# A change to a kernel

A Trainium2 kernel in raw Bass. Each change is traced through the code before it is run; then its result is given, and at the end why.

## The inputs

From the reference program:

~~~python
kernel_name = 'mk_adaln_ffn_d1_seqx_r2_1dd338'
~~~

The reference program's inputs, by name, type and shape:

~~~text
x: float32 [4, 1024, 512]
cond_512: float32 [4, 256]
L0_cond_W: float32 [1536, 512]
L0_cond_b: float32 [512]
L0_ffn_w1: float32 [2048, 512]
L0_ffn_b1: float32 [2048]
L0_ffn_w2: float32 [512, 2048]
L0_ffn_b2: float32 [512]
~~~

## The kernel

This version passes the check below. Parts that the changes do not touch are left out, as marked.

~~~python
from contextlib import ExitStack
import concourse.bass as bass
from concourse import mybir
ALU = mybir.AluOpType
ACT = mybir.ActivationFunctionType
AX = mybir.AxisListType
F32 = mybir.dt.float32
F32R = mybir.dt.float32r
F16 = mybir.dt.float16
I32 = mybir.dt.int32
I16 = mybir.dt.int16
I8 = mybir.dt.int8
U8 = mybir.dt.uint8
P = 128
TB = 512
# ... lines 16 to 21 stand in the diff
    B, S, D = x.shape
    C = cond.shape[1]
    F = w1.shape[0]
    T = B * S
    NB = T // TB
    KD = D // P
    FT = F // P
    TJ = TB // P
    KC = 2 * KD
    CK = C // P
    Q = P // 4
    SLOTS = NB // 2
    FQ = FT // 4
    WC = 4 * D
    HALF = TB // 2
    HB = FT * TB
# ... lines 38 to 42 left out
    x_blocks = x.rearrange("b s d -> (b s) d").rearrange("(n j p) d -> n p j d", p=P, j=TJ)
    x_squares = x.rearrange("b s d -> (b s) d").rearrange("(n q i) (c e) -> n c i q e", q=TQ, i=R, c=CG)
    out_blocks = out.rearrange("b s d -> (b s) d").rearrange("(n j p) d -> n p j d", p=P, j=TJ)
    cw_turned = cond_w.rearrange("(g p k) o -> g p k o", p=P, k=KD)
# ... lines 47 to 53 stand in the diff
            return stack.enter_context(nc.sbuf_tensor(name, shape, dt))
        def sem(name):
            return ctx.enter_context(nc.semaphore(name))
# ... lines 57 to 64 left out
        bias1 = sb("bias1", [P, KD, B])
        bias1_inv = sb("bias1_inv", [P, KD, B])
# ... lines 67 to 69 left out
        s_in_inv = sb("s_in_inv", [P, 1])
# ... lines 71 to 78 stand in the diff
        qb1 = sb("qb1", [P, FT])
# ... lines 80 to 84 left out
        s_h_inv = sb("s_h_inv", [P, 1])
# ... lines 86 to 92 stand in the diff
        pool_q = sb("pool_q", [P, 2 * WC])
        with ExitStack() as first:
            x_in = sb("x_in", [P, 2, TJ * D], F32, first)
            x_hi = sb("x_hi", [P, 2, KD, TB], F32R, first)
# ... lines 97 to 99 left out
        hidden = sb("hidden", [P, SLOTS * HB])
        raw = hidden[:, 2 * HB:4 * HB]
# ... lines 102 to 104 left out
        w_steps = pool_r[:, 3 * KD * D:3 * KD * D + WC // 4].bitcast(I8)
        w_h = [pool_r[:, 3 * KD * D + WC // 4:3 * KD * D + WC // 4 + WC // 2].bitcast(F16),
                pool_r[:, WC // 2:WC].bitcast(F16)]
        rows = pool_r[:, 15 * WC // 4:4 * WC]
        cond_rows = rows[0:B, 0:C].rearrange("b (k p) -> b k p", k=CK)
        condb_rows = rows[0:KD, C:C + P]
# ... lines 111 to 117 stand in the diff
        WS = [quarters[:, i] for i in range(4)]
        def x_quarters(m):
# ... lines 120 to 126 stand in the diff
        PAIRS = [(2, 2, 3), (4, 0, 1), (6, 2, 3)]
        last_tiles_at = [(n, ft) for f in (2, 1) for ft in (FG - f, FT - f) for n in (NB - 2, NB - 1)]
# ... lines 129 to 140 stand in the diff
        R1, R2, R5 = (bank[0], bank[3], bank[6]), (bank[1], bank[4]), (bank[2], bank[5], bank[7])
        x0_landed = [sem(f"x0_landed{j}") for j in range(TJ)]
# ... lines 143 to 151 left out
        dve_step = sem("dve_step")
# ... lines 153 to 163 left out
        w_h_ready = sem("w_h_ready")
        w_turned = [sem("w_turned0"), sem("w_turned1")]
# ... lines 166 to 168 left out
        bias_done = sem("bias_done")
# ... lines 170 to 172 left out
        last_peaked = sem("last_peaked")
# ... lines 174 to 188 stand in the diff
        p_done = {i: sem(f"p{i}_done") for i in (1, 2, 3, 4, 5, 6, 7)}
# ... lines 190 to 196 left out
        h_done = sem("h_done")
        h_taken = sem("h_taken")
        spilled = [sem("spilled0"), sem("spilled1")]
# ... lines 200 to 212 stand in the diff
                      R2[g % 2]]
# ... lines 214 to 219 stand in the diff
            def load_x(n, par):
# ... lines 221 to 223 left out
            def load_chunk(c):
                landed = w_landed[c % 2] if c < NB - 1 else last_w_landed
                if c < KD:
                    sp.dma_start(w_rows[c].rearrange("p (j d) -> p j d", j=4), w1_chunks[c]).then_inc(landed, 16)
                else:
                    sp.dma_start(w_rows[c], w2_chunks[c - KD]).then_inc(landed, 16)
            for j in range(TJ):
                sp.dma_start(x_in[:, 0, j * D:(j + 1) * D], x_blocks[0, :, j, :]).then_inc(x0_landed[j], 16)
            for k in range(1, KD):
                sp.dma_start(cw_in[:, k, :], cw_turned[0, :, k, :]).then_inc(cw_landed[k], 16)
# ... lines 234 to 240 stand in the diff
                    dst = w1_t[:, 4 * c:4 * c + 4, :, :].rearrange("p f k q -> p (f k) q")
                else:
                    dst = w2_t[:, :, (c - KD) * P:(c - KD + 1) * P]
                sp.dma_start_transpose(dst, w_hs[c]).then_inc(w_turned[c % 2], 16)
# ... lines 245 to 248 left out
            for n in range(1, NB - 1):
# ... lines 250 to 260 left out
                if n < NB - 2:
                    sp.wait_ge(w_steps_ready, 4 * n)
# ... lines 263 to 275 stand in the diff
            for n in range(2):
# ... lines 277 to 282 stand in the diff
                sp.wait_ge(c11_taken, 4 * (half + 1))
# ... lines 284 to 290 left out
            def load_xres(i):
                sp.dma_start(x_res[:, i * WC:(i + 1) * WC].rearrange("p (j d) -> p j d", d=D), x_blocks[i + SLOTS]
                             ).then_inc(xres_landed[i % 2], 16)
            sp.wait_ge(p_done[4], 2 * FG)
            load_xres(0)
            sp.wait_ge(xres_landed[0], 16)
            load_xres(2)
            sp.wait_ge(h_done, 2 * FT + 8)
            load_xres(1)
            sp.wait_ge(xres_landed[1], 16)
# ... lines 301 to 337 stand in the diff
        @block.gpsimd
        def _(pool):
            pool.memset(ident[:, :], 0.0).then_inc(zeroed, 1)
            pool.memset(ident_h[:, :], 0.0).then_inc(zeroed, 1)
            pool.wait_ge(zeroed, 2)
# ... lines 343 to 353 stand in the diff
                ins.then_inc(pool_step, 1)
                pool.wait_ge(pool_step, done[0])
            def sum_w(f):
                at = slice(2 * f, 2 * f + 2)
                step(pool.tensor_tensor(WS[0][:, at], W21[:, at], W22[:, at], ALU.add))
                step(pool.tensor_tensor(WS[1][:, at], WS[0][:, at], W11[:, at], ALU.subtract))
                pool.tensor_tensor(WS[2][:, at], W11[:, at], W21[:, at], ALU.subtract).then_inc(ws_ready, 1)
                pool.tensor_tensor(WS[3][:, at], W12[:, at], WS[1][:, at], ALU.subtract).then_inc(ws_ready, 1)
# ... lines 362 to 368 left out
            for par in range(2):
                pool.wait_ge(w_turned[par], 16 * KD // 2)
            pool.wait_ge(w_steps_ready, 4 * (NB - 1))
            pool.wait_ge(act_q_ready, 1)
            sum_w(0)
            sum_w(1)
            pool.wait_ge(act_q_ready, 3)
            pool.wait_ge(first_act_ready, KD + 1)
# ... lines 377 to 392 stand in the diff
            def keep_warm(products, moving, free_bank):
# ... lines 394 to 403 left out
            def relation(n, ot):
                pe.wait_ge(rel_taken, KD * (n - 1) + ot + 1)
                for k in range(KD):
                    if ot == 0:
                        pe.wait_ge(lo_ready, KD * n + k + 1)
                    for w, v in ((cw_hi, x_hi), (cw_hi, x_lo), (cw_lo, x_hi)):
                        mm = product(n, k, ot, w, v)
                mm.then_inc(rel_done, 1)
            keep_warm(26, ident_h[:, :], REL[0])
            for j in range(TJ):
                pe.wait_ge(x0_landed[j], 16)
                for k in range(KD):
                    mm = turned_by_pe(j, k)
# ... lines 417 to 495 left out
            for k in range(1, KD):
                pe.wait_ge(first_act_ready, k + 2)
                for ft in range(BANKS):
                    mm = pe.matmul(bank[ft][:, :], w1_t[:, ft, k, :], act_q[:, k * TB:(k + 1) * TB],
# ... lines 500 to 504 left out
            pe.wait_ge(act_q_ready, 1)
            for ft in range(FT):
                product1(1, ft)
            def part(i, G, w, v, to, start=False):
                for k in range(HK):
                    mm = pe.matmul(to[:, :], w[:, G % FG, k, :], v[:, k * TB:(k + 1) * TB],
                                   start=(start and k == 0), stop=(k == HK - 1),
                                   skip_group_check=not start)
                mm.then_inc(p_done[i], 1)
            def old_tile(b):
                return BANKS + FT + BANKS + b + 1
# ... lines 516 to 528 stand in the diff
                    pe.wait_ge(c21_taken, G - 2)
                part(1, G, W11, x11, R1[G % 3], start=True)
            def part2(G):
                _, _, x21, _ = x_quarters(PAIRS[G // FG][0])
# ... lines 533 to 537 left out
            def part5(G):
                pe.wait_ge(xs_ready, G // FG + 1)
# ... lines 540 to 569 left out
            def plain_tile(n, ft, to):
                for k in range(KD):
                    mm = pe.matmul(to[:, :], w1_t[:, ft, k, :], act_q[:, (n * KD + k) * TB:(n * KD + k + 1) * TB],
# ... lines 573 to 595 left out
            pe.wait_ge(c12_taken, GROUPS)
            for par in range(2):
                pe.wait_ge(w_turned[par], 16 * NB // 2)
            keep_warm(6, w2_t[:, 0, :], R5[0])
# ... lines 600 to 638 stand in the diff
            def take_hi(n, k):
                act.wait_ge(x_turned, KD * n + k + 1)
                act.activation(x_hi[:, n % 2, k, :], XT[k][:, :] if n == 0 else x_t[:, k, :],
                               ACT.Copy, accum_out=xsum[:, n * KD + k:n * KD + k + 1]).then_inc(hi_ready, 1)
            def round_w(c):
                act.wait_ge(winv_ready, c + 1)
                act.wait_ge(w_h_ready, c)
                for j in range(4):
                    t = 0 if c >= KD else j
                    act.activation(w_steps[:, j * D:(j + 1) * D], w_rows[c][:, j * D:(j + 1) * D], ACT.Copy,
                                   scale=winv[:, c % 2 + c // (NB - 1), t:t + 1]).then_inc(w_steps_ready, 1)
            def cast_w(c):
                act.wait_ge(w_steps_ready, 4 * (c + 1))
                if c == NB - 1:
# ... lines 653 to 659 stand in the diff
            act.dma_start(b1_rows, b1.rearrange("(k p) -> k p", p=P)).then_inc(rows_landed, 16)
            for k in range(KD):
                act.wait_ge(cw_landed[k], 16)
                act.activation(cw_hi[:, k, :], cw_in[:, k, :], ACT.Copy).then_inc(cw_hi_ready, 1)
# ... lines 664 to 674 left out
            act.activation(raw[:, (NB * KD - 1) * TB:NB * KD * TB], REL[KD - 1][:, :], ACT.Copy).then_inc(last_taken, 1)
# ... lines 676 to 696 stand in the diff
                act.wait_ge(p_done[1], G + 1)
                act.activation(hidden_tile(PAIRS[G // FG][1], G % FG), R1[G % 3][:, :], ACT.Identity,
                               bias=qb1[:, G % FG:G % FG + 1]).then_inc(p1_kept, 1)
            def keep_x(G):
                act.wait_ge(p_done[6], G + 1)
                act.activation(hidden_tile(PAIRS[G // FG][2], G % FG), R1[G % 3][:, :], ACT.Identity,
                               bias=qb1[:, G % FG:G % FG + 1]).then_inc(x_kept, 1)
            def keep5(G):
# ... lines 705 to 711 stand in the diff
                    for par in range(2):
                        act.wait_ge(spilled[par], 16 + 16 * FQ * (G // FG))
                if G >= 1:
                    keep_x(G - 1)
# ... lines 716 to 751 stand in the diff
            def step(ins):
                done[0] += 1
                ins.then_inc(dve_step, 1)
                dve.wait_ge(dve_step, done[0])
            def mark(ins):
                done[0] += 1
                ins.then_inc(dve_step, 1)
                return done[0]
# ... lines 760 to 778 left out
            def scale_w(n):
                w2_rows = n >= KD
                cols = 1 if w2_rows else 4
# ... lines 782 to 788 left out
                step(dve.tensor_scalar(wmax[:, par, 0:cols], wmax[:, par, 0:cols], EPS, 1.0 / 127.0,
                                       ALU.max, ALU.mult))
# ... lines 791 to 798 stand in the diff
                dve.wait_ge(cols_turned, 1)
# ... lines 800 to 838 left out
            dve.wait_ge(bias_done, 1)
            dve.tensor_copy(bias_parts, XT[0][:, :]).then_inc(parts_ready, 1)
            take_relation(n, 0)
            scale_w(NB - 1)
            take_relation(n, 1)
# ... lines 844 to 850 stand in the diff
                                        condb_col[:, k:k + 1], None, ALU.add)
            step(ins)
# ... lines 853 to 858 left out
            def scale_of(count, scale, inverse, ready):
                dve.wait_ge(top_spread, count)
                all_tops = XT[0][:, 0:P]
                step(dve.tensor_scalar(all_tops, all_tops, 1.0 / 255.0, EPS / 255.0, ALU.mult, ALU.max,
# ... lines 863 to 868 stand in the diff
            scale_of(1, s_in, s_in_inv, s_in_known)
# ... lines 870 to 879 stand in the diff
                if i == 1:
                    dve.tensor_scalar(bias1_inv[:, :, :], bias1[:, :, :], s_in_inv[:, 0:1], None, ALU.mult
                                      ).then_inc(s_in_ready, 1)
            def rounded(value, as_int, kept):
                step(dve.tensor_copy(as_int, value))
                step(dve.tensor_scalar(kept, value, -INT_EDGE, INT_EDGE, ALU.max, ALU.min))
                step(dve.tensor_tensor(value, value, kept, ALU.subtract))
                step(dve.tensor_tensor(value, value, as_int, ALU.add))
            step(dve.tensor_scalar(s1[:, :], sw1[:, :], s_in[:, 0:1], None, ALU.mult))
# ... lines 889 to 914 stand in the diff
                                         accum_out=hmax[:, ft:ft + 1]).then_inc(taken, 1)
            def take11(G):
                dve.wait_ge(p_done[2], G + 1)
                dve.wait_ge(p1_kept, G + 1)
                add_tile(PAIRS[G // FG][1], G % FG, R2[G % 2], c11_taken)
            def take12(G):
                dve.wait_ge(p_done[3], G + 1)
                dve.wait_ge(x_kept, G + 1)
                add_tile(PAIRS[G // FG][2], G % FG, R5[G % 3], c12_taken)
            def take22(G):
                dve.wait_ge(p_done[7], G + 1)
                dve.wait_ge(p5_kept, G + 1)
                add_tile(PAIRS[G // FG][2], FG + G % FG, R1[G % 3], c22_taken)
            def take21(G):
# ... lines 929 to 935 stand in the diff
                        dve.wait_ge(spilled[par], 16 + 16 * FQ * (G // FG))
# ... lines 937 to 941 left out
                if G >= FG:
                    dve.wait_ge(c12_taken, G - FG + 1)
                take11(G)
                if G >= 1:
                    if G > FG:
                        dve.wait_ge(c21_taken, G - FG)
# ... lines 948 to 951 left out
            for i, (n, ft, y_bank) in enumerate(last_tiles):
# ... lines 953 to 962 left out
                if i == 7:
                    dve.wait_ge(h_taken, BANKS + 2 * FT + 7)
                    dve.wait_ge(c12_taken, GROUPS)
                    dve.wait_ge(c21_taken, GROUPS)
                    step(dve.tensor_tensor(htop[:, :], hmax[:, :], s1[:, :], ALU.mult))
                    step(dve.tensor_reduce(col[:, :], htop[:, :], AX.X, ALU.max))
                dve.wait_ge(h_done, 2 * FT + i + 1)
                if i % 2 == 1:
                    dve.wait_ge(h_taken, BANKS + 2 * FT + i)
                take_tile((n - SLOTS) * HB + ft * TB, y_bank, ft, h_taken)
            dve.wait_ge(h_taken, BANKS + 2 * FT + 8)
            dve.tensor_scalar(col[:, :], hmax[:, FT - 1:FT], s1[:, FT - 1:FT], col[:, 0:1], ALU.mult, ALU.max
# ... lines 975 to 1053 stand in the diff
    import numpy as _np
    import concourse.bacc as _bacc
# ... lines 1056 to 1068 left out
~~~

## The check

Each version is built for the chip and then run in the instruction-level simulator with its race detector on. The run must end, and the outputs must be finite and agree with the reference within bounds. A version can fail by a data race, a semaphore race, a deadlock, NaN or inf, wrong values, a read of memory that it has not written, or a refusal by the build. The simulator fills memory that was never written with NaN and refuses most reads of bytes that still belong to an earlier tile. The race detector takes semaphore waits and drains, with what follows from them, as order. Queue order serves between TensorE's matmuls and transposes, except in the row-tile case below; on another engine it does not order a compute instruction's write after an earlier compute instruction's read, whatever the distance. It also counts as data races, when nothing orders them, two engines on one PSUM bank and 32-partition quadrant, reads included; two matmuls from different row tiles of one tiling mode into one bank and quadrant; and two Pool instructions in which different Q7 cores both read or both write the same 16 partitions, the cores being counted from each operand's start partition. A wait on an engine's compute instruction covers its earlier compute instructions. Most reads of SBUF or PSUM bytes last written under another tensor's name are refused, padding included.

## Change 1, to the kernel above

~~~diff
--- before.py
+++ after.py
@@ -16,6 +16,8 @@
 EPS = 1e-8
 LOWEST = -3.0e38
 INT_EDGE = 2.0 ** 31
+OFFSET = 1024.0
+OFFSET_PAIR = 2.0 ** 73 * (1.0 + 25600.0 / 2 ** 23)
 BANKS = 8
 CONDB_AT, B1_AT = 64, 128
 def adaln_quantized_ffn(nc, x, cond, cond_w, cond_b, w1, b1, w2, b2, out):
@@ -47,7 +49,7 @@
     cw_rows = cond_w.rearrange("(k p) o -> p k o", p=P)
     w1_chunks = w1.rearrange("(c j p) d -> c p j d", p=P, j=4)
     w2_chunks = w2.rearrange("(c p) f -> c p f", p=P)
-    end_rows = nc.dram_tensor("end_rows", [2 * D], F32, kind="Internal").ap()
+    end_rows = nc.dram_tensor("end_rows", [3 * D], F32, kind="Internal").ap()
     spill = nc.dram_tensor("hidden_spill", [SLOTS, P, HB], F32, kind="Internal").ap()
     with ExitStack() as ctx:
         def sb(name, shape, dt=F32, stack=ctx):
@@ -71,8 +73,10 @@
         wmax = sb("wmax", [P, 2, 4])
         winv = sb("winv", [P, 3, 4])
         sw1 = sb("sw1", [P, FT])
-        ends = sb("ends", [P, 2, KD])
-        sw2, b2_units = ends[:, 0, :], ends[:, 1, :]
+        ends = sb("ends", [P, 3, KD])
+        sw2, b2_units, off2 = ends[:, 0, :], ends[:, 1, :], ends[:, 2, :]
+        w1_sum = sb("w1_sum", [P, FT])
+        w2_sum = sb("w2_sum", [P, KD])
         sw2_inv = sb("sw2_inv", [P, KD])
         s1 = sb("s1", [P, FT])
         s1_inv = sb("s1_inv", [P, FT])
@@ -86,7 +90,7 @@
         s_quant = sb("s_quant", [P, FT])
         ends_b = sb("ends_b", [P, 2 * D])
         s2_b, b2_b = ends_b[:, 0:D], ends_b[:, D:2 * D]
-        steps = sb("steps", [P, 2, 4, TB], I16)
+        steps = sb("steps", [P, 2, 4, TB], F16)
         w1_t = sb("w1_t", [P, FT, KD, P], F16)
         w2_t = sb("w2_t", [P, FT, D], F16)
         pool_r = sb("pool_r", [P, NB * 1024])
@@ -111,7 +115,7 @@
         b1_rows = rows[0:FT, C + P:C + 2 * P]
         bias_in = rows[:, 0:(KD + CK) * Q].rearrange("p (k q) -> p k q", q=Q)
         act_q = pool_r[:, :].bitcast(F16)
-        act_i = pool_r[:, :].bitcast(I16)
+        act_low = pool_r[:, :].bitcast(U8).rearrange("p (e two) -> p e two", two=2)[:, :, 0]
         FG, HK = FT // 2, KD // 2
         quarters = pool_q[:, :].bitcast(F16).rearrange("p (s f k q) -> p s f k q", s=4, f=FG, k=HK)
         W11, W12, W21, W22 = (w1_t[:, f * FG:(f + 1) * FG, k * HK:(k + 1) * HK, :] for f in range(2) for k in range(2))
@@ -120,7 +124,7 @@
             halves = act_q[:, m * KD * TB:(m + 2) * KD * TB].rearrange("p (n h c) -> p n h c", n=2, h=2)
             return halves[:, 0, 0], halves[:, 1, 0], halves[:, 0, 1], halves[:, 1, 1]
         QT = HK * TB
-        steps_h = steps[:, :, :, :].bitcast(F16).rearrange("p a b t -> p (a b t)")
+        steps_h = steps[:, :, :, :].rearrange("p a b t -> p (a b t)")
         XS = [[act_q[:, 3 * KD * TB:3 * KD * TB + QT]] + [steps_h[:, i * QT:(i + 1) * QT] for i in range(1, 4)],
               [act_q[:, i * QT:(i + 1) * QT] for i in range(4)],
               [act_q[:, (4 + i) * QT:(5 + i) * QT] for i in range(4)]]
@@ -129,12 +133,15 @@
         GROUPS = FG * len(PAIRS) - 2
         x_res = pool_r
         w_in = pool_q[:, :].rearrange("p (b c) -> p b c", b=2)
-        hid_q = [w1_t[:, :, :, :].rearrange("p f k q -> p f (k q)"),
-                 pool_q[:, :].bitcast(F16).rearrange("p (f t) -> p f t", t=TB)]
+        hid_q = [pool_q[:, :].bitcast(F16).rearrange("p (f t) -> p f t", t=TB),
+                 w1_t[:, :, :, :].rearrange("p f k q -> p f (k q)")]
+        hid_words = [pool_q[:, :], w1_t[:, :, :, :].rearrange("p f k q -> p (f k q)").bitcast(F32)]
+        hid_low = [words.bitcast(U8).rearrange("p (f t two) -> p f t two", t=TB, two=2)[:, :, :, 0]
+                   for words in hid_words]
         bias_parts = steps[:, 0, 0:2, :].bitcast(F32).rearrange("p a b -> p (a b)")
+        off2_b = bias_parts
         w_rows = [w_in[:, c % 2, :] for c in range(NB - 1)] + [x_in[:, 0, :]]
         w_hs = [w_h[c % 2] for c in range(NB - 1)] + [x_in[:, 1, WC // 2:WC].bitcast(F16)]
-        steps_u8 = steps[:, :, :, :].bitcast(U8).rearrange("p a b t -> p (a b t)")
         bank = [ctx.enter_context(nc.psum_tensor(f"bank{i}", [P, 512], F32)) for i in range(BANKS)]
         XT = bank[0:4]
         REL = bank[4:8]
@@ -174,15 +181,16 @@
         last_taken = sem("last_taken")
         s_in_known = sem("s_in_known")
         s_in_ready = sem("s_in_ready")
-        act_steps_ready = sem("act_steps_ready")
         qb_ready = sem("qb_ready")
         first_act_ready = sem("first_act_ready")
         s_h_ready = sem("s_h_ready")
+        act_filled = sem("act_filled")
+        hid_filled = sem("hid_filled")
+        consts_ready = sem("consts_ready")
         act_q_ready = sem("act_q_ready")
         ends_ready = sem("ends_ready")
         ends_out = sem("ends_out")
         ends_landed = sem("ends_landed")
-        act_q_late = sem("act_q_late")
         ws_ready = sem("ws_ready")
         xs_ready = sem("xs_ready")
         pool_step = sem("pool_step")
@@ -200,13 +208,10 @@
         reloaded = [sem("reloaded0"), sem("reloaded1")]
         xres_landed = [sem("xres_landed0"), sem("xres_landed1")]
         s_quant_ready = sem("s_quant_ready")
-        steps_ready = sem("steps_ready")
-        first_steps_ready = sem("first_steps_ready")
         first_hid_ready = sem("first_hid_ready")
         hid_ready = sem("hid_ready")
         y_done = sem("y_done")
         y_taken = sem("y_taken")
-        sums_ready = sem("sums_ready")
         stored = [sem("stored0"), sem("stored1")]
         g = GROUPS
         last_banks = [R1[g % 3], R2[g % 2], R5[g % 3], R2[(g - 1) % 2], R1[(g - 2) % 3], R5[(g - 2) % 3], R1[g % 3],
@@ -214,6 +219,8 @@
         last_tiles = [(n, ft, to) for (n, ft), to in zip(last_tiles_at, last_banks)]
         last_pieces = [(j, bank[TJ + j], slice(0, D)) for j in range(TJ - 1)]
         last_pieces += [(TJ - 1, bank[BANKS - 1], slice(0, D // 2)), (TJ - 1, bank[0], slice(D // 2, D))]
+        def tiles_to(n):
+            return n * FT - 1 if n else -1
         block = ctx.enter_context(nc.Block())
         @block.sync
         def _(sp):
@@ -234,7 +241,6 @@
             load_x(1, 1)
             for par in range(2):
                 sp.sem_inc(spilled[par], 16)
-                sp.sem_inc(reloaded[par], 16)
             def turn_w(c):
                 sp.wait_ge(w_h_ready, c + 1)
                 if c < KD:
@@ -263,13 +269,8 @@
                     load_chunk(n + 1)
                 turn_w(n - 1)
             turn_w(NB - 2)
-            sp.wait_ge(ends_ready, 1)
-            sp.dma_start(end_rows.rearrange("(h c p) -> p h c", p=P, h=2), ends[:, :, :],
-                         allow_slow_non_contiguous=True).then_inc(ends_out, 16)
             sp.wait_ge(w_turned[1], 16 * (NB // 2 - 1))
             turn_w(NB - 1)
-            sp.wait_ge(ends_out, 16)
-            sp.dma_start(ends_b[:, :], end_rows.partition_broadcast(P)).then_inc(ends_landed, 16)
             def spill_quarter(n, q):
                 sp.dma_start(spill[n, :, q * 4 * TB:(q + 1) * 4 * TB],
                              hidden[:, n * HB + q * 4 * TB:n * HB + (q + 1) * 4 * TB]).then_inc(spilled[n % 2], 16)
@@ -277,6 +278,14 @@
                 for q in range(FQ):
                     sp.wait_ge(h_taken, BANKS + FT * n + 4 * (q + 1))
                     spill_quarter(n, q)
+                    if n == 0 and q == 1:
+                        sp.wait_ge(ends_ready, 1)
+                        sp.dma_start(end_rows.rearrange("(h c p) -> p h c", p=P, h=3), ends[:, :, :],
+                                     allow_slow_non_contiguous=True).then_inc(ends_out, 16)
+                    if n == 1 and q == 0:
+                        sp.wait_ge(ends_out, 16)
+                        sp.dma_start(ends_b[:, :], end_rows[0:2 * D].partition_broadcast(P)).then_inc(ends_landed, 16)
+                        sp.dma_start(off2_b, end_rows[2 * D:3 * D].partition_broadcast(P)).then_inc(ends_landed, 16)
             for par in range(2):
                 sp.wait_ge(spilled[par], 16 + 16 * FQ)
             for half in range(2):
@@ -301,37 +310,32 @@
             load_xres(3)
             for par in range(2):
                 sp.wait_ge(spilled[par], 16 + 16 * FQ * SLOTS // 2)
-            def reload(n, it, par):
-                sp.wait_ge(reloaded[par], 16 + 16 * FQ * it)
+            def reload(n):
                 for q in range(FQ):
-                    sp.wait_ge(hid_ready, 2 + FQ * n + q + 1)
-                    sp.dma_start(
-                        hidden[:, bass.ds(n * HB + q * 4 * TB, 4 * TB)],
-                        spill[bass.ds(n, 1), :, q * 4 * TB:(q + 1) * 4 * TB].rearrange("a p c -> (a p) c")
-                    ).then_inc(reloaded[par], 16)
-            def store(n, slot, blk, par):
-                sp.wait_ge(y_taken, 2 + n + 1)
-                sp.dma_start(out_blocks[bass.ds(blk, 1), :, :, :].rearrange("a p j d -> (a p) j d"),
-                             x_res[:, bass.ds(slot * WC, WC)].rearrange("p (j d) -> p j d", d=D)
-                             ).then_inc(stored[par], 16)
-            with sp.Fori(0, SLOTS // 2) as it:
-                for par in range(2):
-                    reload(2 * it + par, it, par)
-                for par in range(2):
-                    n = 2 * it + par
-                    store(n, n, n + SLOTS, par)
-                    sp.wait_ge(stored[par], 16 * (it + 1))
-                    sp.wait_ge(xres_landed[par], 16 * (SLOTS // 2 + it))
-                    sp.dma_start(x_res[:, bass.ds(n * WC, WC)].rearrange("p (j d) -> p j d", d=D),
-                                 x_blocks[bass.ds(n, 1), :, :, :].rearrange("a p j d -> (a p) j d")
-                                 ).then_inc(xres_landed[par], 16)
-            for n in range(SLOTS - 1):
-                store(n + SLOTS, n, n, n % 2)
-            n = SLOTS - 1
+                    sp.wait_ge(hid_ready, tiles_to(n) + 4 * (q + 1))
+                    sp.dma_start(hidden[:, n * HB + q * 4 * TB:n * HB + (q + 1) * 4 * TB],
+                                 spill[n, :, q * 4 * TB:(q + 1) * 4 * TB]).then_inc(reloaded[n % 2], 16)
+            def store(n):
+                slot = n % SLOTS
+                sp.wait_ge(y_taken, TJ * (n + 1))
+                sp.dma_start(out_blocks[(n + SLOTS) % NB],
+                             x_res[:, slot * WC:(slot + 1) * WC].rearrange("p (j d) -> p j d", d=D)
+                             ).then_inc(stored[n % 2], 16)
+            reload(0)
+            for n in range(SLOTS):
+                if n < SLOTS - 1:
+                    reload(n + 1)
+                store(n)
+                sp.wait_ge(stored[n % 2], 16 * (n // 2 + 1))
+                sp.wait_ge(xres_landed[n % 2], 16 * (SLOTS // 2 + n // 2))
+                sp.dma_start(x_res[:, n * WC:(n + 1) * WC].rearrange("p (j d) -> p j d", d=D), x_blocks[n]
+                             ).then_inc(xres_landed[n % 2], 16)
+            for n in range(SLOTS, NB - 1):
+                store(n)
             for i, (j, _, cols) in enumerate(last_pieces):
-                sp.wait_ge(y_taken, 2 + NB - 1 + i + 1)
-                sp.dma_start(out_blocks[n, :, j, cols],
-                             x_res[:, n * WC + j * D + cols.start:n * WC + j * D + cols.stop]
+                sp.wait_ge(y_taken, TJ * (NB - 1) + i + 1)
+                sp.dma_start(out_blocks[SLOTS - 1, :, j, cols],
+                             x_res[:, (SLOTS - 1) * WC + j * D + cols.start:(SLOTS - 1) * WC + j * D + cols.stop]
                              ).then_inc(stored[1], 16)
             sp.wait_ge(stored[0], 16 * SLOTS)
             sp.wait_ge(stored[1], 16 * (SLOTS - 1 + len(last_pieces)))
@@ -343,11 +347,24 @@
             for m in (ident, ident_h):
                 pool.affine_select(out=m[:, :], in_=m[:, :], compare_op=ALU.not_equal, fill=1.0, base=0,
                                    pattern=[[-1, P]], channel_multiplier=1).then_inc(ident_ready, 1)
+            def fill(words, i, filled):
+                pool.memset(words[:, i * 1024:(i + 1) * 1024], OFFSET_PAIR).then_inc(filled, 1)
             for n in range(1, NB):
                 for k in range(KD):
                     pool.wait_ge(hi_ready, KD * n + k + 1)
                     pool.tensor_tensor(x_lo[:, n % 2, k, :], x_t[:, k, :], x_hi[:, n % 2, k, :].bitcast(F32),
                                        ALU.subtract).then_inc(lo_ready, 1)
+                if n == 1:
+                    fill(pool_r, 0, act_filled)
+            pool.wait_ge(w_turned[1], 16 * (NB // 2 - 1))
+            fill(pool_r, 1, act_filled)
+            pool.wait_ge(bias_done, 1)
+            for i in range(2, 6):
+                fill(pool_r, i, act_filled)
+            pool.wait_ge(w_turned[0], 16 * NB // 2)
+            pool.wait_ge(w_h_ready, NB)
+            for i in range(6, 8):
+                fill(pool_r, i, act_filled)
             done = [0]
             def step(ins):
                 done[0] += 1
@@ -377,16 +394,20 @@
             sum_x(0)
             sum_w(2)
             sum_w(3)
-            pool.wait_ge(act_steps_ready, 4 * KD)
-            at = slice(4 * KD * TB, 5 * KD * TB)
-            pool.tensor_scalar(act_q[:, at], act_i[:, at], 0.0, 255.0, ALU.max, ALU.min).then_inc(act_q_ready, 1)
-            pool.wait_ge(act_q_ready, 4)
-            pool.wait_ge(act_q_late, 2)
+            pool.wait_ge(act_q_ready, 5)
             pool.wait_ge(h_done, 2 * FT)
             sum_x(1)
-            pool.wait_ge(act_q_late, 3)
+            pool.wait_ge(act_q_ready, NB - 1)
             pool.wait_ge(p_done[4], FG)
             sum_x(2)
+            for i in (3, 5, 6, 7):
+                pool.wait_ge(p_done[i], GROUPS)
+            for i in range(4):
+                fill(hid_words[0], i, hid_filled)
+            pool.wait_ge(p_done[4], GROUPS)
+            pool.wait_ge(h_done, 2 * FT + 8)
+            for i in range(4):
+                fill(hid_words[1], i, hid_filled)
         @block.tensor
         def _(pe):
             pe.wait_ge(ident_ready, 2)
@@ -516,13 +537,7 @@
             def part1(G):
                 x11, _, x21, _ = x_quarters(PAIRS[G // FG][0])
                 if G % FG == 0:
-                    if G // FG == 0:
-                        pe.wait_ge(act_q_ready, 3)
-                    elif G // FG == 1:
-                        pe.wait_ge(act_q_ready, 4)
-                        pe.wait_ge(act_q_late, 2)
-                    else:
-                        pe.wait_ge(act_q_late, 3)
+                    pe.wait_ge(act_q_ready, 2 * (G // FG) + 3)
                 if G < 3:
                     pe.wait_ge(h_taken, old_tile(3 * G))
                 else:
@@ -600,39 +615,35 @@
             pe.wait_ge(top_ready, 1)
             spread_top()
             keep_warm(5, w2_t[:, 0, :], R5[0])
-            pe.sem_inc(y_done, 1)
-            def product2(n, par, tiles, first=False):
+            def product2(n, j, ft, y_bank, cols):
+                return pe.matmul(y_bank[:, cols], hid_q[n % 2][:, ft, j * P:(j + 1) * P], w2_t[:, ft, cols],
+                                 start=(ft == 0), stop=(ft == FT - 1))
+            for n in range(2):
+                if n == 1:
+                    pe.wait_ge(consts_ready, 1)
                 for ft in range(FT):
-                    if first and ft in (1, 2, 4):
-                        pe.wait_ge(first_hid_ready, (3, 4, None, 5)[ft - 1])
-                    elif first and ft in (3, 6):
-                        pe.wait_ge(hid_ready, 2 + ft // 3)
-                    elif not (first and ft == 0) and ft % 4 == 0:
-                        pe.wait_ge(hid_ready, 2 + FQ * n + ft // 4 + 1)
-                    for j in tiles:
-                        if first and ft == 0 and j % 2 == 0:
+                    if n > 0 or ft > 0:
+                        pe.wait_ge(hid_ready, tiles_to(n) + ft + 1)
+                    for j in range(TJ):
+                        if n == 0 and ft == 0 and j % 2 == 0:
                             pe.wait_ge(first_hid_ready, j // 2 + 1)
-                        mm = pe.matmul(bank[TJ * par + j][:, :], hid_q[par][:, ft, j * P:(j + 1) * P],
-                                       w2_t[:, ft, :], start=(ft == 0), stop=(ft == FT - 1))
-                mm.then_inc(y_done, 1)
-            for n in range(2):
-                pe.wait_ge(y_taken, n + 1)
-                product2(n, n, range(TJ), first=(n == 0))
-            with pe.Fori(1, NB // 2 - 1) as it:
-                for par in range(2):
-                    pe.wait_ge(y_taken, 2 * it + par + 1)
-                    product2(2 * it + par, par, range(TJ))
-            pe.wait_ge(y_taken, NB - 2 + 1)
-            product2(NB - 2, 0, range(TJ))
-            pe.wait_ge(y_taken, NB - 1 + 1)
+                        mm = product2(n, j, ft, bank[TJ * n + j], slice(0, D))
+                        if ft == FT - 1:
+                            mm.then_inc(y_done, 1)
+            for n in range(2, NB - 1):
+                for j in range(TJ):
+                    pe.wait_ge(y_taken, TJ * (n - 2) + j + 1)
+                    for ft in range(FT):
+                        if j == 0:
+                            pe.wait_ge(hid_ready, tiles_to(n) + ft + 1)
+                        mm = product2(n, j, ft, bank[TJ * (n % 2) + j], slice(0, D))
+                    mm.then_inc(y_done, 1)
+            n = NB - 1
+            pe.wait_ge(hid_ready, tiles_to(NB))
             for i, (j, y_bank, cols) in enumerate(last_pieces):
-                if i == TJ:
-                    pe.wait_ge(y_taken, NB + 1)
+                pe.wait_ge(y_taken, TJ * (n - 2) + j + 1 if i < TJ else TJ * (n - 1) + 1)
                 for ft in range(FT):
-                    if i == 0 and ft % 4 == 0:
-                        pe.wait_ge(hid_ready, 2 + FQ * (NB - 1) + ft // 4 + 1)
-                    mm = pe.matmul(y_bank[:, cols], hid_q[1][:, ft, j * P:(j + 1) * P], w2_t[:, ft, cols],
-                                   start=(ft == 0), stop=(ft == FT - 1))
+                    mm = product2(n, j, ft, y_bank, cols)
                 mm.then_inc(y_done, 1)
         @block.scalar
         def _(act):
@@ -653,7 +664,14 @@
                     act.wait_ge(x_turned, KD * NB)
                 elif c >= 2:
                     act.wait_ge(w_turned[c % 2], 16 * (c // 2))
-                act.activation(w_hs[c], w_steps, ACT.Copy).then_inc(w_h_ready, 1)
+                if c >= KD:
+                    act.activation(w_hs[c], w_steps, ACT.Copy, accum_out=w2_sum[:, c - KD:c - KD + 1]
+                                   ).then_inc(w_h_ready, 1)
+                    return
+                for j in range(4):
+                    ins = act.activation(w_hs[c][:, j * D:(j + 1) * D], w_steps[:, j * D:(j + 1) * D], ACT.Copy,
+                                         accum_out=w1_sum[:, 4 * c + j:4 * c + j + 1])
+                ins.then_inc(w_h_ready, 1)
             act.dma_start(cw_in[:, 0, :], cw_turned[0, :, 0, :]).then_inc(cw_landed[0], 16)
             act.dma_start(cond_rows, cond.rearrange("b (k p) -> b k p", p=P)).then_inc(rows_landed, 16)
             act.dma_start(condb_rows, cond_b.rearrange("(k p) -> k p", p=P)).then_inc(rows_landed, 16)
@@ -676,21 +694,15 @@
             act.wait_ge(last_taken, 1)
             cast_w(NB - 1)
             act.wait_ge(s_in_ready, 1)
-            act.wait_ge(w_turned[1], 16 * (NB // 2 - 1))
-            act_steps = steps_u8[:, 0:KD * TB]
-            def round_act(n, to):
+            def round_act(n):
+                act.wait_ge(act_filled, n + 1)
                 for k in range(KD):
-                    act.activation(to[:, k * TB:(k + 1) * TB], raw[:, (n * KD + k) * TB:(n * KD + k + 1) * TB],
-                                   ACT.Identity, scale=s_in_inv[:, 0:1], bias=bias1_inv[:, k, n // 2:n // 2 + 1]
-                                   ).then_inc(act_steps_ready, 1)
-            for n in range(1, 5):
-                round_act(n, act_i[:, n * KD * TB:(n + 1) * KD * TB])
-            act.wait_ge(w_turned[0], 16 * NB // 2)
-            for i, n in enumerate((6, 5, 7)):
-                act.wait_ge(act_q_late, i)
-                round_act(n, act_steps)
-                act.wait_ge(act_steps_ready, KD * (5 + i))
-                act.activation(act_q[:, n * KD * TB:(n + 1) * KD * TB], act_steps, ACT.Copy).then_inc(act_q_late, 1)
+                    at = slice((n * KD + k) * TB, (n * KD + k + 1) * TB)
+                    ins = act.activation(act_low[:, at], raw[:, at], ACT.Identity, scale=s_in_inv[:, 0:1],
+                                         bias=bias1_inv[:, k, n // 2:n // 2 + 1])
+                ins.then_inc(act_q_ready, 1)
+            for n in range(1, NB):
+                round_act(n)
             def hidden_tile(slot, ft):
                 return hidden[:, slot * HB + ft * TB:slot * HB + (ft + 1) * TB]
             def keep1(G):
@@ -705,7 +717,7 @@
                 act.wait_ge(p_done[5], G + 1)
                 act.activation(hidden_tile(PAIRS[G // FG][2], FG + G % FG), R5[G % 3][:, :], ACT.Identity,
                                bias=qb1[:, FG + G % FG:FG + G % FG + 1]).then_inc(p5_kept, 1)
-            act.wait_ge(act_steps_ready, KD * (NB - 1))
+            act.wait_ge(act_q_ready, NB - 1)
             act.wait_ge(qb_ready, 1)
             for G in range(GROUPS + 1):
                 if G % FG == 0 and G > 0:
@@ -716,36 +728,20 @@
                 if G < GROUPS:
                     keep1(G)
                     keep5(G)
-            def quantize_hidden(n, slot, q):
-                act.wait_ge(hid_ready, FQ * n + q + 1)
-                for f in range(4):
-                    ft = 4 * q + f
-                    ins = act.activation(steps[:, q % 2, f, :], hidden[:, bass.ds(slot * HB + ft * TB, TB)],
-                                         ACT.Copy, scale=s_quant[:, ft:ft + 1])
-                ins.then_inc(steps_ready, 1)
             act.wait_ge(s_h_ready, 1)
             act.activation(s_quant[:, :], s1[:, :], ACT.Copy, scale=s_h_inv[:, 0:1]).then_inc(s_quant_ready, 1)
             act.wait_ge(s_quant_ready, 1)
-            act.sem_inc(steps_ready, 1)
-            for ft in range(1, 8):
-                ins = act.activation(steps[:, ft // 4, ft % 4, :], hidden[:, ft * TB:(ft + 1) * TB], ACT.Copy,
-                                     scale=s_quant[:, ft:ft + 1])
-                if ft < 4 or ft == 5:
-                    ins.then_inc(first_steps_ready, 1)
-            ins.then_inc(steps_ready, 1)
-            for q in range(2, FQ):
-                quantize_hidden(0, 0, q)
-            for q in range(FQ):
-                quantize_hidden(1, 1, q)
-            with act.Fori(2, SLOTS) as slot:
-                for q in range(FQ):
-                    quantize_hidden(slot, slot, q)
-            with act.Fori(0, SLOTS // 2) as it:
-                for par in range(2):
-                    slot = 2 * it + par
-                    act.wait_ge(reloaded[par], 16 + 16 * FQ * (it + 1))
-                    for q in range(FQ):
-                        quantize_hidden(SLOTS + slot, slot, q)
+            for n in range(NB):
+                if n < 2:
+                    act.wait_ge(hid_filled, 4 * (n + 1))
+                else:
+                    act.wait_ge(y_done, TJ * (n - 1))
+                if n >= SLOTS:
+                    act.wait_ge(reloaded[n % 2], 16 * FQ * ((n - SLOTS) // 2 + 1))
+                for ft in range(1 if n == 0 else 0, FT):
+                    act.activation(hid_low[n % 2][:, ft, :],
+                                   hidden[:, n % SLOTS * HB + ft * TB:n % SLOTS * HB + (ft + 1) * TB],
+                                   ACT.Copy, scale=s_quant[:, ft:ft + 1]).then_inc(hid_ready, 1)
         @block.vector
         def _(dve):
             done = [0]
@@ -791,8 +787,6 @@
                 dve.tensor_copy(sw2[:, n - KD:n - KD + 1] if w2_rows else sw1[:, 4 * n:4 * n + 4],
                                 wmax[:, par, 0:cols]).then_inc(sw_ready, 1)
                 dve.reciprocal(winv[:, par + n // (NB - 1), 0:cols], wmax[:, par, 0:cols]).then_inc(winv_ready, 1)
-            dve.sem_inc(hid_ready, 2)
-            dve.sem_inc(y_taken, 1)
             step(dve.memset(hmax[:, :], LOWEST))
             step(dve.memset(raw_max[:, :], LOWEST))
             def take_columns():
@@ -844,7 +838,9 @@
             dve.wait_ge(sw_ready, NB)
             dve.wait_ge(b2_landed, 16)
             step(dve.reciprocal(sw2_inv[:, :], sw2))
-            dve.tensor_tensor(b2_units, b2_units, sw2_inv[:, :], ALU.mult).then_inc(ends_ready, 1)
+            step(dve.tensor_tensor(b2_units, b2_units, sw2_inv[:, :], ALU.mult))
+            dve.wait_ge(w_h_ready, KD)
+            step(dve.tensor_scalar(w1_sum[:, :], w1_sum[:, :], -OFFSET, None, ALU.mult))
             dve.wait_ge(bias_done, 2)
             for k in range(KD):
                 ins = dve.tensor_scalar(bias1[:, k, :], XT[3][:, k * B:(k + 1) * B],
@@ -863,6 +859,7 @@
                                        accum_out=scale[:, :]))
                 dve.reciprocal(inverse[:, :], scale[:, :]).then_inc(ready, 1)
                 dve.wait_ge(ready, 1)
+            dve.wait_ge(act_filled, 1)
             dve.wait_ge(rel_done, NB * KD)
             dve.tensor_scalar(bias_parts, REL[KD - 1][:, :], bias1[:, KD - 1, B - 1:B], col[:, 0:1],
                               ALU.add, ALU.max, accum_out=col[:, :]).then_inc(last_peaked, 1)
@@ -870,10 +867,8 @@
             for i, (k, cols) in enumerate([(0, slice(0, HALF)), (0, slice(HALF, TB))]
                                           + [(k, slice(0, TB)) for k in range(1, KD)]):
                 at = slice(k * TB + cols.start, k * TB + cols.stop)
-                step(dve.tensor_scalar(steps[:, 1, k, cols], raw[:, at], bias1[:, k, 0:1],
-                                       s_in_inv[:, 0:1], ALU.add, ALU.mult))
-                dve.tensor_scalar(act_q[:, at], steps[:, 1, k, cols], 0.0, 255.0,
-                                  ALU.max, ALU.min).then_inc(first_act_ready, 1)
+                dve.tensor_scalar(act_low[:, at], raw[:, at], bias1[:, k, 0:1], s_in_inv[:, 0:1],
+                                  ALU.add, ALU.mult).then_inc(first_act_ready, 1)
                 if i == 0:
                     dve.wait_ge(last_taken, 1)
                     dve.sem_inc(h_taken, BANKS)
@@ -889,26 +884,23 @@
             step(dve.reciprocal(s1_inv[:, :], s1[:, :]))
             step(dve.tensor_tensor(qb1[:, :], b1_col[:, :], s1_inv[:, :], ALU.mult))
             rounded(qb1[:, :], qb1_i[:, :], qb1_t[:, :])
+            step(dve.tensor_tensor(qb1[:, :], qb1[:, :], w1_sum[:, :], ALU.add))
             dve.sem_inc(qb_ready, 1)
-            def clip_act(n):
-                dve.wait_ge(act_steps_ready, KD * n)
-                at = slice(n * KD * TB, (n + 1) * KD * TB)
-                dve.tensor_scalar(act_q[:, at], act_i[:, at], 0.0, 255.0, ALU.max, ALU.min).then_inc(act_q_ready, 1)
-            clip_act(1)
             def take_tile(at, y_bank, ft, taken):
                 dve.tensor_scalar(hidden[:, at:at + TB], y_bank[:, :], qb1[:, ft:ft + 1], hmax[:, ft:ft + 1],
                                   ALU.add, ALU.max, accum_out=hmax[:, ft:ft + 1]).then_inc(taken, 1)
-            def take_h(n, clips):
+            def take_h(n):
                 dve.wait_ge(h_taken, BANKS + FT * n)
                 for ft in range(FT):
                     if n == 0 and ft == FT // 4:
                         dve.wait_ge(w_turned[1], 16 * NB // 2)
+                    if n == 0 and ft == FT // 2:
+                        dve.wait_ge(w_h_ready, NB)
+                        dve.tensor_scalar(off2, w2_sum[:, :], -OFFSET, None, ALU.mult).then_inc(ends_ready, 1)
                     dve.wait_ge(h_done, FT * n + ft + 1)
                     take_tile(n * HB + ft * TB, bank[ft % BANKS], ft, h_taken)
-                    if ft in clips:
-                        clip_act(clips[ft])
-            take_h(0, {5: 2, 13: 3})
-            take_h(1, {})
+            take_h(0)
+            take_h(1)
             def add_tile(slot, ft, y_bank, taken):
                 tile = hidden[:, slot * HB + ft * TB:slot * HB + (ft + 1) * TB]
                 dve.tensor_tensor_reduce(tile, tile, y_bank[:, :], 1.0, hmax[:, ft:ft + 1], ALU.add, ALU.max,
@@ -929,7 +921,7 @@
                 dve.wait_ge(p_done[4], G + 1)
                 take_tile(PAIRS[G // FG][1] * HB + (FG + G % FG) * TB, R1[G % 3], FG + G % FG, c21_taken)
             dve.wait_ge(h_taken, BANKS + 2 * FT)
-            dve.wait_ge(act_steps_ready, KD * (NB - 1))
+            dve.wait_ge(act_q_ready, NB - 1)
             for G in range(GROUPS):
                 if G % FG == 2 and G > FG:
                     for par in range(2):
@@ -975,79 +967,32 @@
                               ).then_inc(top_ready, 1)
             dve.wait_ge(xs_ready, len(PAIRS))
             scale_of(2, s_h, s_h_inv, s_h_ready)
-            def cast_hidden(n, q, par):
-                dve.wait_ge(steps_ready, FQ * n + q + 1)
-                if q == 0:
-                    dve.wait_ge(y_done, n)
-                dve.tensor_scalar(hid_q[par][:, 4 * q:4 * q + 4, :], steps[:, q % 2, :, :], 0.0, 255.0,
-                                  ALU.max, ALU.min).then_inc(hid_ready, 1)
-            last_x = (SLOTS - 1) * WC
-            def finish_last():
-                for i, (j, y_bank, cols) in enumerate(last_pieces):
-                    y, xs = y_bank[:, cols], x_res[:, last_x + j * D + cols.start:last_x + j * D + cols.stop]
-                    dve.wait_ge(y_done, NB - 1 + 2 + i)
-                    step(dve.tensor_tensor(y, y, s2_b[:, cols], ALU.mult))
-                    dve.tensor_tensor(xs, xs, y, ALU.add).then_inc(y_taken, 1)
-            def finish(n, par, slot, landed, casts=()):
-                xs = [x_res[:, bass.ds(slot * WC + j * D, D)] for j in range(TJ)]
-                ys = [bank[TJ * par + j][:, :] for j in range(TJ)]
-                dve.wait_ge(xres_landed[par], landed)
-                for j in range(TJ):
-                    dve.tensor_tensor(xs[j], xs[j], b2_b, ALU.add).then_inc(sums_ready, 1)
-                dve.wait_ge(y_done, n + 2)
-                for j in range(TJ):
-                    dve.tensor_tensor(ys[j], ys[j], s2_b, ALU.mult).then_inc(sums_ready, 1)
-                for q in casts:
-                    cast_hidden(n + 2, q, par)
-                for j in range(TJ):
-                    dve.wait_ge(sums_ready, 2 * TJ * n + TJ + j + 1)
-                    ins = dve.tensor_tensor(xs[j], xs[j], ys[j], ALU.add)
-                ins.then_inc(y_taken, 1)
+            dve.wait_ge(hid_filled, 4)
             for cols in (slice(0, HALF), slice(HALF, TB)):
-                step(dve.tensor_scalar(steps[:, 0, 0, cols], hidden[:, cols], s1[:, 0:1], s_h_inv[:, 0:1],
-                                       ALU.mult, ALU.mult))
-                dve.tensor_scalar(hid_q[0][:, 0, cols], steps[:, 0, 0, cols], 0.0, 255.0, ALU.max, ALU.min
-                                  ).then_inc(first_hid_ready, 1)
-            for par in range(2):
-                dve.wait_ge(w_turned[par], 16 * NB // 2)
-            for f in range(1, 4):
-                dve.wait_ge(first_steps_ready, f)
-                dve.tensor_scalar(hid_q[0][:, f, :], steps[:, 0, f, :], 0.0, 255.0, ALU.max, ALU.min
-                                  ).then_inc(first_hid_ready if f < 3 else hid_ready, 1)
-            dve.wait_ge(first_steps_ready, 4)
-            dve.tensor_scalar(hid_q[0][:, 4:6, :], steps[:, 1, 0:2, :], 0.0, 255.0, ALU.max, ALU.min
-                              ).then_inc(first_hid_ready, 1)
-            dve.wait_ge(steps_ready, 2)
-            dve.tensor_scalar(hid_q[0][:, 6:8, :], steps[:, 1, 2:4, :], 0.0, 255.0, ALU.max, ALU.min
-                              ).then_inc(hid_ready, 1)
-            dve.wait_ge(ends_landed, 16)
+                dve.tensor_scalar(hid_low[0][:, 0, cols], hidden[:, cols], s1[:, 0:1], s_h_inv[:, 0:1],
+                                  ALU.mult, ALU.mult).then_inc(first_hid_ready, 1)
+            dve.wait_ge(ends_landed, 32)
             step(dve.tensor_scalar(s2_b, s2_b, s_h[:, 0:1], None, ALU.mult))
             step(dve.tensor_scalar(b2_b, b2_b, s_h_inv[:, 0:1], None, ALU.mult))
-            cast_hidden(0, 2, 0)
             rounded(b2_b, bank[4][:, :].bitcast(I32), bank[5][:, :])
-            dve.sem_inc(y_taken, 1)
-            cast_hidden(0, 3, 0)
-            step(dve.tensor_tensor(b2_b, b2_b, s2_b, ALU.mult))
-            with dve.Fori(0, SLOTS // 2) as it:
-                for par in range(2):
-                    n = 2 * it + par
-                    for q in range(FQ):
-                        cast_hidden(n + 1, q, 1 - par)
-                    finish(n, par, n, 16 * (it + 1))
-            for slot in range(SLOTS - 2):
-                n = SLOTS + slot
-                for q in range(FQ):
-                    cast_hidden(n + 1, q, (n + 1) % 2)
-                finish(n, n % 2, slot, 16 * (SLOTS // 2 + slot // 2 + 1), casts=(0, 1) if n == NB - 3 else ())
-            dve.wait_ge(xres_landed[1], 16 * SLOTS)
-            for j in range(TJ):
-                xs = x_res[:, last_x + j * D:last_x + (j + 1) * D]
-                x_summed = mark(dve.tensor_tensor(xs, xs, b2_b, ALU.add))
-            dve.wait_ge(dve_step, x_summed)
-            for q in range(2, FQ):
-                cast_hidden(NB - 1, q, 1)
-            finish(NB - 2, 0, SLOTS - 2, 16 * SLOTS)
-            finish_last()
+            step(dve.tensor_tensor(b2_b, b2_b, off2_b, ALU.add))
+            dve.sem_inc(consts_ready, 1)
+            def finish(n, i, j, y_bank, cols):
+                y = y_bank[:, cols]
+                at = n % SLOTS * WC + j * D
+                xs = x_res[:, at + cols.start:at + cols.stop]
+                dve.wait_ge(y_done, TJ * n + i + 1)
+                step(dve.tensor_tensor(y, y, b2_b[:, cols], ALU.add))
+                step(dve.tensor_tensor(y, y, s2_b[:, cols], ALU.mult))
+                dve.tensor_tensor(xs, xs, y, ALU.add).then_inc(y_taken, 1)
+            for n in range(NB):
+                dve.wait_ge(xres_landed[n % 2], 16 * (n // 2 + 1))
+                if n < NB - 1:
+                    for j in range(TJ):
+                        finish(n, j, j, bank[TJ * (n % 2) + j], slice(0, D))
+                else:
+                    for i, (j, y_bank, cols) in enumerate(last_pieces):
+                        finish(n, i, j, y_bank, cols)
     return nc
 _INS = ['x', 'cond_512', 'L0_cond_W', 'L0_cond_b', 'L0_ffn_w1', 'L0_ffn_b1', 'L0_ffn_w2', 'L0_ffn_b2']
 def kernel(**inputs):
~~~

### Trace

Step 1. The hunks in order.
- Constants: `OFFSET`, `OFFSET_PAIR`. `end_rows` grows to 3*D; `ends` to [P,3,KD] with `off2`; new `w1_sum`, `w2_sum`.
- `steps` becomes F16. `act_i` gives way to `act_low`, the low bytes of `act_q`.
- `hid_q` swaps `pool_q` and `w1_t`; new `hid_words`, `hid_low`; `off2_b` aliases `bias_parts`.
- Semaphores: `act_filled`, `hid_filled`, `consts_ready` in; `act_steps_ready`, `act_q_late`, `steps_ready`, `first_steps_ready`, `sums_ready` out.
- Sync: `reloaded` starts at 0; the ends DMAs move into the spill loop; reload and store are unrolled.
- Pool: eight `pool_r` fills, eight hidden fills, new waits.
- PE: per-tile `hid_ready` waits, `y_done` per j.
- ACT: sums in `cast_w`, direct byte writes in `round_act` and for hidden.
- DVE: offset corrections, first tile, new `finish`.

Step 2. Is the constant right? 2^73 has biased exponent 200, which puts 0x64000000 in the word; mantissa 25600 = 0x6400. The word is 0x64006400, two fp16 values of 1024. A low byte u makes 1024+u, with spacing 1 below 2048. The encoding is exact.

Step 3. Do the quarter sums stay exact? The W side forms W21+W22, minus W11, W11-W21, W12 minus the sum, with no offset. That is the A side of the seven-product scheme, so the x side takes differences: x12-x11 loses the offset, and x22-(x12-x11) lies in 1024-255..1024+510, below 2048. The body of `sum_x` is left out; the W pattern fixes this form. The products are bilinear, so subtracting 1024 times the row sum of w1 corrects all of them.

Step 4. Correction sums. For c<4, `accum_out=w1_sum[:, 4 * c + j:...]` sums D columns of row tile 4c+j; for c>=4, `w2_sum[:, c - KD]` sums F. DVE waits `w_h_ready, KD` for w1 and `w_h_ready, NB` for w2. `qb1` is rounded first, then gets `w1_sum`. In `b2_b`, rounding precedes `off2_b`. A random w2 row gives 1024*sqrt(2048)*40, about 1.9 million, under 2^24. Values agree.

Step 5. Activation fills. With NB=8, KD=4, each block takes 1024 words. `w_h[1]` is words 1024..2047, block 1, and its fill waits `w_turned[1]` at 48 (c=1,3,5; c=7 is in x_in). `w_steps` and `w_h[0]` are words 6144..7679 in blocks 6 and 7; those fills wait `w_turned[0]` at 64 and `w_h_ready` at 8. Blocks 2 to 5 wait `bias_done, 1`. If cw_hi and cw_lo live there, their last reader is relation(7), and its place relative to the bias product on PE is left out. This stays open; it is not used as a finding. Block 0 is similar, its earlier users being left out.

Step 6. Activation counts. ACT waits `act_filled, n + 1` for n=1..7 and adds one `act_q_ready` each. PE needs 3, 5, 7 for the pairs (2,3), (4,5), (6,7): `2 * (G // FG) + 3` gives exactly these. Pool waits 5 and then 7 before `sum_x(1)` and `sum_x(2)`. DVE waits `act_filled, 1` before block 0. Raw's blocks 1 to 7 are freed for ACT and DVE by `act_q_ready, NB - 1`. No cycle appears: Pool's fills need the x_lo subtractions before them, transposes, casts and bias.

Step 7. Ends. DVE gives `ends_ready` in take_h(0) at ft=8; SP waits for it after h_taken 8+8=16, which arrives before ft=8. DVE does not depend on SP there. The two DMAs raise `ends_landed` to 32 and DVE waits 32. `off2_b` is steps elements 0..1023 as F16; `XS[0]` uses elements 1024 and up. The older `bias_parts` accesses lie before h_taken 28 through DVE and `bias_done, 2`. Closed.

Step 8. Hidden fills. `pool_q` holds WS, read by products 3, 5, 6, 7; each is awaited at GROUPS=22. `w1_t` is refilled after p_done[4] at 22 and h_done 2*FT+8. Each is 4096 words, four memsets of 1024. ACT waits 4 for n=0 and 8 for n=1; DVE waits 4 for tile 0. Closed on the printed lines.

Step 9. PE and ACT in the second product. `tiles_to(0)` = -1 since tile 0 comes from DVE. ACT adds 15 for n=0. PE at n=0, ft=1 waits 1; at n=1, ft=0 waits 16; at n=7 waits 127 = 15+7*16. ACT at n=2 waits y_done 4, block 0 finished; at n=7 it waits 24. Reloaded for n=4 needs 64, four DMAs of 16; for n=6, 128. `consts_ready` guards banks 4 and 5 as scratch before n=1. Counts agree.

Step 10. Who reads the slots that reload overwrites? `reload(0)` waits `hid_ready, tiles_to(n) + 4 * (q + 1)`: for q=0 the value is 3. ACT alone increments `hid_ready`, for ft=1, 2, 3. The DMA then writes `hidden[:, 0:2048]`, tile 0 included. Tile 0 is read by DVE: `dve.tensor_scalar(hid_low[0][:, 0, cols], hidden[:, cols], ...)`, which signals `first_hid_ready`. Does SP wait on that? Only PE does. Before the change, `hid_ready` came from DVE, so the wait covered the read.

Step 11. Could another chain order it? ACT's hid_ready depends on `s_h_ready`, given by DVE before those reads, and on `hid_filled`, given by Pool. SP's earlier waits are `xres_landed`, `h_done`, `spilled`; the spill waits concern older DMAs. y_taken enters SP only in `store(0)`, after reload(0) and reload(1). With ACT running ft=1..3 while DVE performs tile 0, nothing makes the DMA follow the DVE read. ACT's own reads of tiles 1..3 are covered; for n=1, value 19 covers ft 0..3 of slot 1, all by ACT. Only slot 0, tile 0 is bare.

Step 12. `finish`. The y steps are separated by `step`; stores wait y_taken 4(n+1). The xs add reads the landed row after `xres_landed` 16*(n//2+1). PE reuses a bank for (n,j) after y_taken 4(n-2)+j+1. The last half piece in bank 0 waits 4*6+1=25, covering block 6, j=0. Fine.

Step 13. Weighing. The arithmetic, fills and counts hold on what is printed, with the bias ordering unseen. The certain gap is the DVE read of `hidden[:, 0:512]` against the SP reload DMA: it is unordered on every schedule, even if the read usually ends first in time. The race detector should report it; no deadlock or earlier refusal is seen. The forecast is a data race.

Verdict before the run: it fails with a data race (chance of passing: 8 in 100).

### Result

The version failed with a data race.

~~~text
RaceCondition: Single-core race (core 0)
WRITE(hidden) without proper synchronization with prior op READ(hidden) which is DVE instruction #338, but this WRITE is only synchronized with DVE instructions through #337. The current op is SDMA packets on HWDGE queue of SP (qSPDynamicHW) engines 0,1,2,3,4,5,6,7,8,9,10,11,12,13,14,15 (#77 on engine 0).
Prior Instruction I-3514 : DVE TensorScalarPtr wait:S[hid_filled]>=4 out=[dt.uint8@pool_q_set:[[16384, 128], [2, 256]]] in=[dt.float32@hidden_set:[[32768, 128], [1, 256]], dt.float32@s1_set:[[16, 128], [1, 1]], dt.float32@s_h_inv_set:[[1, 128], [1, 1]]] op0=AluOpType.mult reverse0=False op1=AluOpType.mult reverse1=False apply_transpose=False is_tensor_scalar_addr=False is_scalar_tensor_tensor=False is_tensor_tensor_scan=False negate_second_output=False  update:S[first_hid_ready]++1
Current Instruction I-179 :  SP DMACopy wait:S[hid_ready]>=3 out=[dt.float32@hidden_set:[[32768, 128], [1, 2048]]] in=[dt.float32@hidden_spill_set:[[8192, 128], [1, 2048]]] queue=qSPDynamicHW mode=Copy oob_is_err=True cce_op=AluOpType.bypass single_packet=False ant_dge_precooked=True  update:S[reloaded0]+=16
~~~

## Trying a fix

Step 10 found it: SP's I-179, waiting `hid_ready` 3, overwrites what DVE's I-3514 (#338) reads; SP covers only #337. `first_hid_ready` at 2 covers both half reads. `reload` also lost its `reloaded` wait: whether increments of `reload(2)`, `reload(3)` can mix into ACT's 64 is left open here.

~~~diff
--- before.py
+++ after.py
@@ -312,4 +312,6 @@
                 sp.wait_ge(spilled[par], 16 + 16 * FQ * SLOTS // 2)
             def reload(n):
+                if n >= 2:
+                    sp.wait_ge(reloaded[n % 2], 16 * FQ * (n // 2))
                 for q in range(FQ):
                     sp.wait_ge(hid_ready, tiles_to(n) + 4 * (q + 1))
@@ -322,4 +324,5 @@
                              x_res[:, slot * WC:(slot + 1) * WC].rearrange("p (j d) -> p j d", d=D)
                              ).then_inc(stored[n % 2], 16)
+            sp.wait_ge(first_hid_ready, 2)
             reload(0)
             for n in range(SLOTS):
~~~

The count 2 comes only after both DVE halves of tile 0, and DVE needs nothing from the reloads to reach it, so no cycle arises. The waits for 64 precede the third and fourth reloads, whose predecessors of the same parity need no later SP work. ACT's waits for 64 and 128 keep their counts. The remaining risk is an order or value fault in the second product that the early stop hid. Chance of passing: 83 in 100.

The patched version passed the check.

The pass confirms that the wait for `first_hid_ready` 2 orders `reload(0)`; no run was made on a chip. A chip does not need the waits of the `reloaded` hunk. "can mix into ACT's 64" is false of a chip: SP already waits for `stored[0]` at 16, then `stored[1]`, and by the Trainium skill's DMA page each engine's store increment lands after its earlier reload writes, their increments among them.

## Why change 1 failed

Deciding rule, from the check: a write must be ordered after an earlier read on another engine by semaphore waits or drains, or what follows from them. Before the change DVE itself raised `hid_ready` to 3, with its clip of tile 3, after it had read tile 0, so the wait in `reload` covered that read.

The chip has no such order either, since engines synchronize only through semaphores. Whether the write would in fact overtake the read there was not run.

The trace in hindsight. Steps 10 and 11 decided it.

Step 11 is false in "SP's earlier waits are `xres_landed`, `h_done`, `spilled`". SP also waits on `h_taken`, `ends_ready`, `c11_taken` and `p_done[4]` among others, but none follows the tile 0 read, so the conclusion stands.

Step 3 rested on the left-out body of `sum_x`. Step 5 left open the `cw_hi` and relation order. The patched version leaves those lines as they are and passes, which settles both doubts for the checker.

To carry over. When a semaphore's increments move from one engine to another and one tile keeps its own semaphore, check for every wait used to free a buffer that it still covers the reader of that odd tile.
